# A change to a kernel

A Trainium2 kernel in Tile for eight cores. Each change is traced through the code before it is run; then its result is given, and at the end why.

## The inputs

From the reference program:

~~~python
kernel_name = 'mk_adj_resnorm_d2_adj_r2_a3da42'
~~~

The reference program's inputs, by name, type and shape, before any split over the cores:

~~~text
x: bfloat16 [4096, 64]
adj: bfloat16 [4096, 4096]
L0_gnn_W_gat: bfloat16 [64, 64]
L0_gnn_a_gat: bfloat16 [128, 1]
L0_gnn_w_ih_e: bfloat16 [192, 128]
L0_gnn_w_hh_e: bfloat16 [192, 64]
L0_gnn_b_ih_e: bfloat16 [192]
L0_gnn_b_hh_e: bfloat16 [192]
L0_gnn_w_ih_n: bfloat16 [192, 64]
L0_gnn_w_hh_n: bfloat16 [192, 64]
L0_gnn_b_ih_n: bfloat16 [192]
L0_gnn_b_hh_n: bfloat16 [192]
L1_gnn_t: bfloat16 [1]
~~~

## The kernel

This version passes the check below. Lines that stand in the diff are not repeated here, as marked.

~~~python
# ... lines 1 to 3 stand in the diff
BF = mybir.dt.bfloat16
F32 = mybir.dt.float32
ALU = mybir.AluOpType
ACT = mybir.ActivationFunctionType
NEG = 9000000000000000.0
# ... lines 9 to 247 stand in the diff
~~~

## The check

Each version is built for the chip and then run in the instruction-level simulator with its race detector on. The run must end, and the outputs must be finite and agree with the reference within bounds. A version can fail by a data race, a semaphore race, a deadlock, NaN or inf, wrong values, a read of memory that it has not written, or a refusal by the build. The simulator fills memory that was never written with NaN and refuses most reads of bytes that still belong to an earlier tile. Tile gives a tile its slot at its first write; tiles of one tag take their slots in the order in which the code first writes them, while other ready work may be reordered; a deadlock over slots is found when the kernel is built.

## Change 1, to the kernel above

~~~diff
--- before.py
+++ after.py
@@ -1,3 +1,4 @@
+import contextlib
 import concourse.bass as bass
 from concourse import mybir
 from concourse.masks import make_identity
@@ -9,239 +10,430 @@
 EPS = 1e-5
 NT = 4
 GROUPS = [list(range(8))]
+CHUNKS = {0: [(0, 8), (8, 16), (16, 24), (24, 32)], 1: [(0, 16), (16, 32)],
+          2: [(0, 16), (16, 32)], 3: [(0, 16), (16, 24), (24, 32)]}
+RELU_DVE = {(2, 1), (3, 0), (3, 1), (3, 2)}
 def input_shard_spec():
     return {"adj": (("core_a", "core_b", "hbm"), None)}
+class Op:
+    def __init__(self, eng, dur, due, deps, fn, take=None, give=None):
+        self.eng, self.dur, self.due, self.deps, self.fn = eng, dur, due, deps, fn
+        self.take, self.give, self.start, self.end = take, give, None, None
+class Graph:
+    def __init__(self):
+        self.ops = []
+    def add(self, eng, dur, due, deps, fn, **kw):
+        op = Op(eng, dur, due, [d for d in deps if d is not None], fn, **kw)
+        self.ops.append(op)
+        return op
+    def landed(self, at):
+        op = Op(None, 0, 0, [], None)
+        op.start, op.end = at, at
+        return op
+    def order(self, slots):
+        free, left, done = {}, list(self.ops), []
+        while left:
+            best = None
+            for i, op in enumerate(left):
+                if any(d.end is None for d in op.deps):
+                    continue
+                if op.take and slots[op.take] == 0:
+                    continue
+                at = free.get(op.eng, 0.0)
+                for d in op.deps:
+                    at = max(at, d.end + (0.0 if d.eng is None else 0.2 if d.eng == "PE" and op.eng != "PE" else 0.13))
+                key = (at, op.due, i)
+                if best is None or key < best[0]:
+                    best = (key, i, at)
+            _, i, at = best
+            op = left.pop(i)
+            op.start, op.end = at, at + op.dur
+            free[op.eng] = op.end
+            if op.take:
+                slots[op.take] -= 1
+            if op.give:
+                slots[op.give] += 1
+            done.append(op)
+        return sorted(done, key=lambda o: o.start)
 def kernel(tc, ins, outs):
     nc = tc.nc
     adj, x = ins["adj"], ins["x"]
     out = outs[0]
-    pid_g = nc.gpsimd.partition_id()
-    with (
-        tc.sbuf_pool(name="const", bufs=1) as cp,
-        tc.sbuf_pool(name="work", bufs=2) as wp,
-        tc.sbuf_pool(name="fn", bufs=3) as fp,
-        tc.psum_pool(name="pacc", bufs=2) as pap,
-        tc.psum_pool(name="pgate", bufs=2) as pgp,
-        tc.psum_pool(name="ptr", bufs=2) as ptp,
-        tc.psum_pool(name="pset", bufs=2) as psp,
-    ):
-        idb = cp.tile([128, 128], BF, name="idb")
+    E = mybir.EngineType
+    with contextlib.ExitStack() as stack:
+        cp = stack.enter_context(tc.sbuf_pool(name="const", bufs=1))
+        bp = stack.enter_context(tc.psum_pool(name="bank", bufs=1))
+        tp = stack.enter_context(tc.psum_pool(name="tr", bufs=2))
+        stack.enter_context(tc.manual_schedule(engines={E.PE, E.DVE, E.Activation, E.SP, E.Pool}))
+        def sb(name, shape, dt=F32):
+            return cp.tile(shape, dt, name=name)
+        aT = [sb(f"aT{t}", [128, 32, 128], BF) for t in range(NT)]
+        xq = sb("xq", [128, 32, 66], BF)
+        x_v = x[:, :].rearrange("(k p) f -> p k f", p=128)
+        wieT = sb("wieT", [128, 1, 192], BF)
+        for k0 in range(0, 32, 8):
+            nc.scalar.dma_start(out=xq[:, k0:k0 + 8, 0:64], in_=x_v[:, k0:k0 + 8, :])
+        for t in range(NT):
+            for c, (k0, k1) in enumerate(CHUNKS[t]):
+                nc.sync.dma_start_transpose(out=aT[t][:, k0:k1, :],
+                                            in_=adj[128 * t:128 * (t + 1), 128 * k0:128 * k1])
+                if (t, c) == (1, 0):
+                    nc.sync.dma_start_transpose(out=wieT[:], in_=ins["L0_gnn_w_ih_e"][:, :])
+        pid = nc.gpsimd.partition_id()
+        db = sb("db", [128, 4], BF)
+        nc.gpsimd.dma_start(out=db[:], in_=adj[:, :].flatten()[bass.ds(pid * 512, 512, 4097)]
+                            .rearrange("(t p) -> p t", p=128))
+        xo = sb("xo", [128, 4, 65], BF)
+        nc.gpsimd.dma_start(out=xo[:, :, 0:64],
+                            in_=x[bass.ds(pid * 512, 512), :].rearrange("(t p) f -> p t f", t=4))
+        idb = sb("idb", [128, 128], BF)
         make_identity(nc, idb[:])
-        nidb = cp.tile([128, 128], BF, name="nidb")
-        xq = cp.tile([128, 32, 66], BF, name="xq")
-        nc.gpsimd.memset(xq[:, :, 64:65], 1.0)
-        aT = [cp.tile([128, 32, 128], BF, name=f"aT{t}") for t in range(NT)]
-        x_v = x[:, :].rearrange("(k p) f -> p k f", p=128)
-        wieT = cp.tile([128, 1, 192], BF, name="wieT")
-        def load_a(t, k0, k1):
-            nc.sync.dma_start_transpose(out=aT[t][:, k0:k1, :],
-                                        in_=adj[128 * t:128 * (t + 1), 128 * k0:128 * k1])
-        def load_x(k0, k1):
-            nc.scalar.dma_start(out=xq[:, k0:k1, 0:64], in_=x_v[:, k0:k1, :])
-        for k0 in range(0, 32, 8):
-            load_a(0, k0, k0 + 8)
-            load_x(k0, k0 + 8)
-        load_a(1, 0, 16)
-        nc.sync.dma_start_transpose(out=wieT[:], in_=ins["L0_gnn_w_ih_e"][:, :])
-        load_a(1, 16, 32)
-        for t in range(2, NT):
-            load_a(t, 0, 16)
-            load_a(t, 16, 32)
-        x_own = cp.tile([128, 4, 64], BF, name="x_own")
-        nc.gpsimd.dma_start(out=x_own[:],
-                            in_=x[bass.ds(pid_g * 512, 512), :].rearrange("(t p) f -> p t f", t=4))
-        wnat = cp.tile([96, 3, 2, 64], BF, name="wnat")
+        wnat = sb("wnat", [96, 3, 2, 64], BF)
         for n, key in enumerate(("w_hh_e", "w_hh_n", "w_ih_n")):
-            nc.scalar.dma_start(out=wnat[:, n], in_=ins["L0_gnn_" + key][:, :].rearrange("(c p) f -> p c f", p=96))
-        wg = cp.tile([64, 64], BF, name="wg")
-        av = cp.tile([64, 2], BF, name="av")
-        nc.scalar.dma_start(out=wg[:], in_=ins["L0_gnn_W_gat"][:, :])
-        nc.scalar.dma_start(out=av[:], in_=ins["L0_gnn_a_gat"][:, :].rearrange("(c p) o -> p (c o)", p=64))
-        wh = cp.tile([66, 512], BF, name="wh")
-        nc.gpsimd.memset(wh[:], 0.0)
+            nc.gpsimd.dma_start(out=wnat[:, n], in_=ins["L0_gnn_" + key][:, :].rearrange("(c p) f -> p c f", p=96))
+        wg = sb("wg", [64, 64], BF)
+        av = sb("av", [64, 2], BF)
+        nc.gpsimd.dma_start(out=wg[:], in_=ins["L0_gnn_W_gat"][:, :])
+        nc.gpsimd.dma_start(out=av[:], in_=ins["L0_gnn_a_gat"][:, :].rearrange("(c p) o -> p (c o)", p=64))
+        wh = sb("wh", [66, 512], BF)
+        xT = sb("xT", [66, 4, 128], BF)
+        nhalf = sb("nhalf", [128, 1])
+        warm = sb("warm", [128, 128], BF)
+        wgT = sb("wgT", [64, 65], BF)
+        nc.vector.memset(warm[:], 0.0)
+        nc.vector.memset(xq[:, :, 64:65], 1.0)
+        nc.vector.memset(xo[:, :, 64:65], 1.0)
+        nc.vector.memset(wh[64:66, :], 0.0)
+        nc.vector.memset(xT[64:66, :, :], 1.0)
+        nc.vector.memset(nhalf[:], -0.5)
+        nc.vector.memset(wgT[:], 0.0)
         bias = {k: ins["L0_gnn_" + k][:].rearrange("(o f) -> o f", o=1)
                 for k in ("b_ih_e", "b_hh_e", "b_ih_n", "b_hh_n")}
-        nc.scalar.dma_start(out=wh[64:65, 0:192], in_=bias["b_ih_e"])
-        nc.scalar.dma_start(out=wh[64:65, 192:384], in_=bias["b_ih_n"])
-        nc.scalar.dma_start(out=wh[65:66, 0:128], in_=bias["b_hh_e"][:, 0:128])
-        nc.scalar.dma_start(out=wh[65:66, 192:320], in_=bias["b_hh_n"][:, 0:128])
-        nc.scalar.dma_start(out=wh[65:66, 384:448], in_=bias["b_hh_e"][:, 128:192])
-        nc.scalar.dma_start(out=wh[65:66, 448:512], in_=bias["b_hh_n"][:, 128:192])
-        nc.vector.tensor_scalar(nidb[:], idb[:], -1.0, None, ALU.mult)
-        nhalf = cp.tile([128, 1], F32, name="nhalf")
-        nc.gpsimd.memset(nhalf[:], -0.5)
-        xT = cp.tile([66, 4, 128], BF, name="xT")
-        nc.gpsimd.memset(xT[64:66, :, :], 1.0)
-        xo1 = cp.tile([128, 4, 65], BF, name="xo1")
-        xo2 = cp.tile([128, 4, 65], BF, name="xo2")
-        nc.gpsimd.memset(xo1[:, :, 64:65], 1.0)
-        nc.gpsimd.memset(xo2[:, :, 64:65], -1.0)
-        nc.gpsimd.tensor_copy(xo1[:, :, 0:64], x_own[:])
-        nc.gpsimd.tensor_copy(xo2[:, :, 0:64], x_own[:])
-        mine = cp.tile([128, 4, 64], BF, name="mine")
-        every = cp.tile([128, 4, 8, 64], BF, name="every")
-        wc = cp.tile([64, 192], BF, name="wc")
-        uu = cp.tile([128, 195], F32, name="uu")
-        def setup():
-            pw = psp.tile([64, 3, 2, 96], BF, name="pw")
+        nc.gpsimd.dma_start(out=wh[64:65, 0:192], in_=bias["b_ih_e"])
+        nc.gpsimd.dma_start(out=wh[64:65, 192:384], in_=bias["b_ih_n"])
+        nc.gpsimd.dma_start(out=wh[65:66, 0:128], in_=bias["b_hh_e"][:, 0:128])
+        nc.gpsimd.dma_start(out=wh[65:66, 192:320], in_=bias["b_hh_n"][:, 0:128])
+        nc.gpsimd.dma_start(out=wh[65:66, 384:448], in_=bias["b_hh_e"][:, 128:192])
+        nc.gpsimd.dma_start(out=wh[65:66, 448:512], in_=bias["b_hh_n"][:, 128:192])
+        tl = sb("tl", [128, 1])
+        nc.scalar.activation(tl[:], nhalf[:], ACT.Tanh)
+        B = [bp.tile([128, 512], F32, name=f"B{i}") for i in range(6)]
+        for i in range(26):
+            nc.tensor.matmul(B[5][:, 0:128], warm[:], warm[:], start=(i == 0), stop=(i == 25),
+                             skip_group_check=True)
+        g = Graph()
+        V, S, P, G = "DVE", "ACT", "PE", "POOL"
+        def dv(n, mode=1, ptr=0):
+            return (66 + n / mode) / 960 + 0.061 * ptr
+        def ac(n, psum=True):
+            return (n + (60 if psum else 112)) / 1200
+        def pe(n):
+            return n / 1950 + 0.01
+        l_d, l_x, l_w, l_b = (g.landed(v) for v in (12.0, 12.8, 15.0, 20.5))
+        df = sb("df", [128, 4])
+        dh = sb("dh", [128, 4])
+        cf = sb("cf", [128, 4, 4])
+        xcb = sb("xcb", [128, 4, 2, 65], BF)
+        xcf = sb("xcf", [128, 4, 2, 64])
+        idf = sb("idf", [128, 128])
+        o_df = g.add(V, dv(4), 12, [l_d], lambda: nc.vector.tensor_copy(df[:], db[:]))
+        o_c = [g.add(V, dv(4), 12, [l_d], fn) for fn in (
+            lambda: nc.vector.tensor_scalar(cf[:, :, 0], db[:], 0.0, -1.0, ALU.is_gt, ALU.mult),
+            lambda: nc.vector.tensor_scalar(cf[:, :, 1], db[:], 0.0, -1.0, ALU.is_lt, ALU.mult),
+            lambda: nc.vector.tensor_scalar(cf[:, :, 2], db[:], -1.0, 0.0, ALU.mult, ALU.min),
+            lambda: nc.vector.tensor_scalar(cf[:, :, 3], db[:], -1.0, None, ALU.mult),
+        )]
+        o_dh = g.add(V, dv(4), 28, [l_d], lambda: nc.vector.tensor_scalar(dh[:], db[:], 0.5, None, ALU.mult))
+        o_idf = g.add(V, dv(128), 13, [], lambda: nc.vector.tensor_copy(idf[:], idb[:]))
+        o_xcb = g.add(V, dv(520), 13, [l_x] + o_c, lambda: nc.vector.tensor_tensor(
+            xcb[:], xo[:].unsqueeze(2).to_broadcast([128, 4, 2, 65]),
+            cf[:, :, 0:2].unsqueeze(3).to_broadcast([128, 4, 2, 65]), ALU.mult))
+        o_xcf = g.add(V, dv(512), 13, [l_x] + o_c, lambda: nc.vector.tensor_tensor(
+            xcf[:], xo[:, :, 0:64].unsqueeze(2).to_broadcast([128, 4, 2, 64]),
+            cf[:, :, 2:4].unsqueeze(3).to_broadcast([128, 4, 2, 64]), ALU.mult))
+        winT = sb("winT", [64, 192], BF)
+        wc = sb("wc", [64, 192], BF)
+        uu = sb("uu", [128, 195])
+        nab = sb("nab", [64, 2, 128], BF)
+        pt = {}
+        def tr(key, shape, dt=BF):
+            pt[key] = tp.tile(shape, dt, name="tr")
+            return pt[key]
+        def f_w():
+            pw = tr("w", [64, 3, 2, 96])
             for n in range(3):
                 for c in range(2):
                     nc.tensor.transpose(pw[:, n, c, :], wnat[:, n, c, :], idb[0:96, 0:96])
-            pw3 = pw[:].rearrange("p n c f -> p n (c f)")
-            nc.vector.tensor_copy(wh[0:64, 0:384].rearrange("p (n f) -> p n f", n=2)[:, :, 0:128], pw3[:, 0:2, 0:128])
-            nc.vector.tensor_copy(wh[0:64, 384:512].rearrange("p (n f) -> p n f", n=2), pw3[:, 0:2, 128:192])
-            winT = cp.tile([64, 192], BF, name="winT")
-            nc.vector.tensor_copy(winT[:], pw3[:, 2, :])
-            px = psp.tile([64, 5, 128], BF, name="pw")
+        o_w = g.add(P, pe(576), 15, [l_w], f_w, take="tr")
+        def pw3():
+            return pt["w"][:].rearrange("p n c f -> p n (c f)")
+        o_wh = [g.add(S, ac(256), 16, [o_w], lambda: nc.scalar.copy(
+                    wh[0:64, 0:384].rearrange("p (n f) -> p n f", n=2)[:, :, 0:128], pw3()[:, 0:2, 0:128])),
+                g.add(S, ac(128), 16, [o_w], lambda: nc.scalar.copy(
+                    wh[0:64, 384:512].rearrange("p (n f) -> p n f", n=2), pw3()[:, 0:2, 128:192]))]
+        o_winT = g.add(S, ac(192), 16, [o_w] + o_wh, lambda: nc.scalar.copy(winT[:], pw3()[:, 2, :]), give="tr")
+        def f_x():
+            px = tr("x", [64, 5, 128])
             for s in range(4):
-                nc.tensor.transpose(px[:, s, :], x_own[:, s, :], idb[:])
+                nc.tensor.transpose(px[:, s, :], xo[:, s, 0:64], idb[:])
             nc.tensor.transpose(px[:, 4, 0:64], wg[:], idb[0:64, 0:64])
-            nc.vector.tensor_copy(xT[0:64, :, :], px[:, 0:4, :])
-            wgT = cp.tile([64, 65], BF, name="wgT")
-            nc.gpsimd.memset(wgT[:], 0.0)
-            nc.vector.tensor_copy(wgT[:, 0:64], px[:, 4, 0:64])
-            pc = psp.tile([128, 512], F32, name="pw")
-            nc.tensor.matmul(pc[0:64, 0:192], wgT[:, 0:64], winT[:], start=True, stop=True)
-            nc.vector.tensor_copy(wc[:], pc[0:64, 0:192])
-            nab = cp.tile([64, 2, 128], BF, name="nab")
-            nc.vector.tensor_scalar(nab[:], av[:].unsqueeze(2).to_broadcast([64, 2, 128]), -1.0, None, ALU.mult)
-            pu = psp.tile([128, 512], F32, name="pw")
+        o_x = g.add(P, pe(576), 15, [l_x, l_w], f_x, take="tr")
+        o_xT = g.add(S, ac(512), 16, [o_x], lambda: nc.scalar.copy(xT[0:64, :, :], pt["x"][:, 0:4, :]))
+        o_wgT = g.add(S, ac(64), 16, [o_x, o_xT], lambda: nc.scalar.copy(wgT[:, 0:64], pt["x"][:, 4, 0:64]), give="tr")
+        o_pc = g.add(P, pe(192), 17, [o_wgT, o_winT], lambda: nc.tensor.matmul(
+            tr("c", [64, 192], F32)[:], wgT[:, 0:64], winT[:], start=True, stop=True), take="tr")
+        o_wc = g.add(S, ac(192), 17, [o_pc], lambda: nc.scalar.copy(wc[:], pt["c"][:]), give="tr")
+        o_nab = g.add(V, dv(256), 16, [l_w], lambda: nc.vector.tensor_scalar(
+            nab[:], av[:].unsqueeze(2).to_broadcast([64, 2, 128]), -1.0, None, ALU.mult))
+        def f_u():
+            pu = tr("u", [128, 195], F32)
             for s in range(3):
                 nc.tensor.matmul(pu[:, 65 * s:65 * (s + 1)], nab[:, s % 2, :], wgT[:], start=True, stop=True,
                                  skip_group_check=True)
-            nc.vector.tensor_copy(uu[:], pu[:, 0:195])
+        o_u = g.add(P, pe(195), 17, [o_wgT, o_nab], f_u, take="tr")
+        o_uu = g.add(S, ac(195), 17, [o_u], lambda: nc.scalar.copy(uu[:], pt["u"][:]), give="tr")
         LO = (0, 65, 130, 194)
         WD = (65, 65, 64, 64)
-        def stream(t):
-            acc = pap.tile([128, 260], F32, name="acc")
-            a = aT[t]
-            first = True
-            for u in range(2):
-                ks = slice(16 * u, 16 * u + 16)
-                mp = fp.tile([128, 16, 128], BF, name="mp")
-                mn = fp.tile([128, 16, 128], BF, name="mn")
-                rl = fp.tile([128, 16, 128], BF, name="rl")
-                nh = 2 if t == 0 else 1
-                for h in range(nh):
-                    w = 16 // nh
-                    o = slice(w * h, w * h + w)
-                    i = slice(16 * u + w * h, 16 * u + w * h + w)
-                    nc.vector.tensor_scalar(mp[:, o, :], a[:, i, :], 0.0, None, ALU.is_gt)
-                    nc.vector.tensor_scalar(mn[:, o, :], a[:, i, :], 0.0, None, ALU.is_lt)
-                    nc.scalar.activation(rl[:, o, :], a[:, i, :], ACT.Relu)
-                for k in range(16):
-                    for f, src in enumerate((mp, mn, rl, a)):
-                        kk = 16 * u + k if f == 3 else k
-                        nc.tensor.matmul(acc[:, LO[f]:LO[f] + WD[f]], src[:, kk, :], xq[:, 16 * u + k, 0:WD[f]],
-                                         start=first, stop=False, skip_group_check=True)
-                        first = False
-            nf = fp.tile([128, 4, 128], BF, name="nf")
-            nc.gpsimd.tensor_tensor(nf[:, 3, :], a[:, bass.ds(pid_g * 4 + t, 1), :].rearrange("p k i -> p (k i)"),
-                                    nidb[:], ALU.mult)
-            nc.gpsimd.tensor_scalar(nf[:, 0, :], nf[:, 3, :], 0.0, -1.0, ALU.is_lt, ALU.mult)
-            nc.gpsimd.tensor_scalar(nf[:, 1, :], nf[:, 3, :], 0.0, -1.0, ALU.is_gt, ALU.mult)
-            nc.gpsimd.tensor_scalar(nf[:, 2, :], nf[:, 3, :], 0.0, None, ALU.min)
-            for f in range(4):
-                w = WD[f] if f < 3 else 65
-                nc.tensor.matmul(acc[:, LO[f]:LO[f] + w], nf[:, f, :], (xo1 if f < 3 else xo2)[:, t, 0:w],
-                                 start=False, stop=(f == 3), skip_group_check=True)
-            return acc
-        def tail(t, acc):
-            pg = pgp.tile([128, 512], F32, name="pg")
-            nc.tensor.matmul(pg[:], xT[:, t, :], wh[:], start=True, stop=False, skip_group_check=True)
-            pn = acc[:, 0:130].rearrange("p (c f) -> p c f", c=2)
+        bank = {0: (0, 0, 0, 0), 1: (1, 1, 1, 1), 2: (2, 2, 2, 2), 3: (0, 0, 1, 4)}
+        pgb = {0: 3, 1: 4, 2: 5, 3: 3}
+        acc_free = {}
+        def acc(t, f):
+            return B[bank[t][f]][:, LO[f]:LO[f] + WD[f]]
+        land = {}
+        at = {0: (11.8, 14.3, 15.3, 16.3), 1: (18.3, 20.4), 2: (22.3, 24.3), 3: (26.3, 27.4, 28.6)}
+        for t in range(NT):
+            for c in range(len(CHUNKS[t])):
+                land[t, c] = g.landed(at[t][c])
+        x_land = [g.landed(v) for v in (12.0, 13.0, 13.7, 14.4)]
+        clock = [12.5]
+        fn = {}
+        main = {}
+        def masks(t, c):
+            k0, k1 = CHUNKS[t][c]
+            n = (k1 - k0) * 128
+            for f, nm in enumerate(("mp", "mn", "rl")):
+                fn[f, t, c] = sb(f"{nm}{t}_{c}", [128, k1 - k0, 128], BF)
+            src = aT[t][:, k0:k1, :]
+            due = clock[0] - 1.5
+            fn["mp", t, c] = g.add(V, dv(n, 4), due, [land[t, c]], lambda: nc.vector.tensor_scalar(
+                fn[0, t, c][:], src, 0.0, None, ALU.is_gt))
+            fn["mn", t, c] = g.add(V, dv(n, 4), due, [land[t, c]], lambda: nc.vector.tensor_scalar(
+                fn[1, t, c][:], src, 0.0, None, ALU.is_lt))
+            if (t, c) in RELU_DVE:
+                fn["rl", t, c] = g.add(V, dv(n, 4), due + 0.3, [land[t, c]], lambda: nc.vector.tensor_scalar(
+                    fn[2, t, c][:], src, 0.0, None, ALU.max))
+            else:
+                fn["rl", t, c] = g.add(S, ac(n, False), due - 0.5, [land[t, c]], lambda: nc.scalar.activation(
+                    fn[2, t, c][:], src, ACT.Relu))
+        def products(t, c, f, first):
+            k0, k1 = CHUNKS[t][c]
+            dep = [land[t, c]] if f == 3 else [fn[("mp", "mn", "rl")[f], t, c]]
+            for h in range(k0, k1, 8):
+                def go(h=h):
+                    for k in range(h, h + 8):
+                        lhsT = aT[t][:, k, :] if f == 3 else fn[f, t, c][:, k - k0, :]
+                        nc.tensor.matmul(acc(t, f), lhsT, xq[:, k, 0:WD[f]], start=False, stop=False,
+                                         skip_group_check=True)
+                main.setdefault((t, f), []).append(
+                    g.add(P, pe(8 * WD[f]), clock[0], dep + [x_land[h // 8], first[f]], go))
+                clock[0] += pe(8 * WD[f])
+        def corrections(t, deps):
+            w = (E.PE,)
+            b = bank[t]
+            def go_b():
+                nc.tensor.matmul(B[b[0]][:, 0:130], idb[:], xcb[:, t].rearrange("p c f -> p (c f)"),
+                                 start=True, stop=False, skip_group_check=True)
+            pb = g.add(P, pe(130), clock[0], [o_xcb] + deps[b[0]], go_b)
+            if b[2] == b[3]:
+                def go_f():
+                    nc.tensor.matmul(B[b[2]][:, 130:258], idf[:], xcf[:, t].rearrange("p c f -> p (c f)"),
+                                     start=False, stop=False, skip_group_check=True)
+                pf = g.add(P, pe(512), clock[0], [o_xcf, o_idf, pb], go_f)
+                return [pb, pb, pf, pf]
+            pr = []
+            for f in (2, 3):
+                def go_1(f=f):
+                    nc.tensor.matmul(acc(t, f), idf[:], xcf[:, t, f - 2, :], start=True, stop=False,
+                                     skip_group_check=True)
+                pr.append(g.add(P, pe(256), clock[0], [o_xcf, o_idf] + deps[b[f]], go_1))
+            return [pb, pb] + pr
+        mine = sb("mine", [128, 4, 64], BF)
+        every = sb("every", [128, 4, 8, 64], BF)
+        def tail(t, end, readers):
+            last = t == NT - 1
+            w = {}
+            def W(name, shape, dt=F32):
+                w[name] = sb(f"{name}{t}", shape, dt)
+                return w[name]
+            pg = B[pgb[t]]
+            pn = B[bank[t][0]][:, 0:130].rearrange("p (c f) -> p c f", c=2)
+            accP = B[bank[t][0]][:, 0:130]
             cnt = pn[:, :, 64]
-            s_b = wp.tile([128, 2, 64], BF, name="s_b")
-            nc.scalar.copy(s_b[:], pn[:, :, 0:64])
-            pst = ptp.tile([128, 128], BF, name="pst")
-            nc.tensor.transpose(pst[:], s_b[:].rearrange("p c f -> p (c f)"), idb[:])
-            sT = wp.tile([128, 128], BF, name="sT")
-            nc.scalar.copy(sT[:], pst[:])
-            nc.tensor.matmul(pg[:, 0:192], sT[:], wieT[:, 0, :], start=False, stop=False, skip_group_check=True)
-            fe = wp.tile([128, 2], F32, name="fe")
-            jk = wp.tile([128, 130], F32, name="jk")
+            x_t = xo[:, t, 0:64]
+            A = {}
+            def op(name, eng, dur, before, deps, fnc, **kw):
+                A[name] = g.add(eng, dur, end - before, [A.get(d, None) if isinstance(d, str) else d for d in deps],
+                                fnc, **kw)
+            PN = main[t, 0] + main[t, 1]
+            RA = main[t, 2] + main[t, 3]
+            if not last:
+                PN = PN + RA
+            op("pgx", P, pe(512), 6.5, [o_xT, l_b, l_w] + o_wh + readers.get(pgb[t], []), lambda: nc.tensor.matmul(
+                pg[:], xT[:, t, :], wh[:], start=True, stop=False, skip_group_check=True))
+            s_b = W("s_b", [128, 2, 64], BF)
+            op("s_b", S, ac(128), 6.5, PN, lambda: nc.scalar.copy(s_b[:], pn[:, :, 0:64]))
+            sT = W("sT", [128, 128], BF)
+            op("T1", P, pe(128), 6.2, ["s_b"], lambda: nc.tensor.transpose(
+                tr(("s", t), [128, 128])[:], s_b[:].rearrange("p c f -> p (c f)"), idb[:]), take="tr")
+            op("sT", S, ac(128), 6.0, ["T1"], lambda: nc.scalar.copy(sT[:], pt["s", t][:]), give="tr")
+            op("gs", P, pe(192), 5.8, ["sT", "pgx"], lambda: nc.tensor.matmul(
+                pg[:, 0:192], sT[:], wieT[:, 0, :], start=False, stop=False, skip_group_check=True))
+            fe = W("fe", [128, 2])
+            jk = [W(f"jk{c}_", [128, 130]) for c in range(2)]
             for c in range(2):
-                nc.vector.scalar_tensor_tensor(jk[:], acc[:, 0:130], 1.0, uu[:, 65 * c:65 * c + 130],
-                                               ALU.mult, ALU.mult, accum_out=fe[:, c:c + 1])
-            ng = wp.tile([128, 2], F32, name="ng")
-            nc.vector.tensor_scalar(ng[:], cnt, 0.0, NEG, ALU.is_le, ALU.mult)
-            fl2 = wp.tile([128, 2], F32, name="fl2")
-            nc.vector.scalar_tensor_tensor(fl2[:], fe[:], 0.2, fe[:], ALU.mult, ALU.min)
-            fk = wp.tile([128, 2], F32, name="fk")
-            nc.vector.tensor_tensor(fk[:], fl2[:], ng[:], ALU.add)
-            mx = wp.tile([128, 1], F32, name="mx")
-            nc.vector.scalar_tensor_tensor(mx[:], fk[:, 0:1], NEG, fk[:, 1:2], ALU.min, ALU.min)
-            ex = wp.tile([128, 3], F32, name="ex")
-            nc.scalar.activation(ex[:, 1:3], fk[:], ACT.Exp, bias=mx[:], scale=-1.0)
-            den = wp.tile([128, 1], F32, name="den")
-            jk2 = wp.tile([128, 2], F32, name="jk2")
-            nc.vector.scalar_tensor_tensor(jk2[:], cnt, 1.0, ex[:, 1:3], ALU.max, ALU.mult, accum_out=den[:])
-            nc.vector.tensor_tensor(ex[:, 0:1], ex[:, 1:2], ex[:, 2:3], ALU.subtract)
-            ri = wp.tile([128, 1], F32, name="ri")
-            nc.vector.reciprocal(ri[:], den[:])
-            ww = wp.tile([128, 3], F32, name="ww")
-            nc.vector.tensor_scalar(ww[:], ex[:], ri[:], None, ALU.mult)
-            g1 = wp.tile([128, 64], F32, name="g1")
-            nc.vector.tensor_scalar(g1[:], acc[:, 130:194], ww[:, 0:1], None, ALU.mult)
-            gb = wp.tile([128, 64], BF, name="gb")
-            nc.vector.scalar_tensor_tensor(gb[:], acc[:, 194:258], ww[:, 2:3], g1[:], ALU.mult, ALU.add)
-            dv = wp.tile([128, 1], F32, name="dv")
-            nc.vector.tensor_copy(dv[:], acc[:, 258:259])
-            pgt = ptp.tile([64, 128], BF, name="pst")
-            nc.tensor.transpose(pgt[:], gb[:], idb[:])
-            gT = wp.tile([64, 128], BF, name="gT")
-            nc.scalar.copy(gT[:], pgt[:])
-            nc.tensor.matmul(pg[:, 192:384], gT[:], wc[:], start=False, stop=True, skip_group_check=True)
+                op(f"f{c}", V, dv(130), 6.6, PN + [o_uu], lambda c=c: nc.vector.scalar_tensor_tensor(
+                    jk[c][:], accP, 1.0, uu[:, 65 * c:65 * c + 130], ALU.mult, ALU.mult, accum_out=fe[:, c:c + 1]))
+            ng, fl2, fk = W("ng", [128, 2]), W("fl2", [128, 2]), W("fk", [128, 2])
+            op("ng", V, dv(2), 6.4, PN, lambda: nc.vector.tensor_scalar(ng[:], cnt, 0.0, NEG, ALU.is_le, ALU.mult))
+            op("fl2", V, dv(2), 6.2, ["f0", "f1"], lambda: nc.vector.scalar_tensor_tensor(
+                fl2[:], fe[:], 0.2, fe[:], ALU.mult, ALU.min))
+            op("fk", V, dv(2), 6.0, ["fl2", "ng"], lambda: nc.vector.tensor_tensor(fk[:], fl2[:], ng[:], ALU.add))
+            mx = W("mx", [128, 1])
+            op("mx", V, dv(2), 5.8, ["fk"], lambda: nc.vector.scalar_tensor_tensor(
+                mx[:], fk[:, 0:1], NEG, fk[:, 1:2], ALU.min, ALU.min))
+            ex = W("ex", [128, 3])
+            op("ex", S, ac(2), 5.6, ["mx"], lambda: nc.scalar.activation(
+                ex[:, 1:3], fk[:], ACT.Exp, bias=mx[:], scale=-1.0))
+            den, jk2, ri, ww = W("den", [128, 1]), W("jk2", [128, 2]), W("ri", [128, 1]), W("ww", [128, 3])
+            op("den", V, dv(2), 5.3, ["ex"], lambda: nc.vector.scalar_tensor_tensor(
+                jk2[:], cnt, 1.0, ex[:, 1:3], ALU.max, ALU.mult, accum_out=den[:]))
+            op("exd", V, dv(2), 5.3, ["ex"], lambda: nc.vector.tensor_tensor(
+                ex[:, 0:1], ex[:, 1:2], ex[:, 2:3], ALU.subtract))
+            op("ri", V, dv(1), 5.1, ["den"], lambda: nc.vector.reciprocal(ri[:], den[:]))
+            op("ww", V, dv(3, 1, 1), 4.9, ["ri", "exd"], lambda: nc.vector.tensor_scalar(
+                ww[:], ex[:], ri[:], None, ALU.mult))
+            g1, gb = W("g1", [128, 64]), W("gb", [128, 64], BF)
+            op("g1", S, ac(64), 4.7, ["ww"] + main[t, 2], lambda: nc.scalar.activation(
+                g1[:], acc(t, 2), ACT.Copy, scale=ww[:, 0:1]))
+            op("gb", V, dv(64, 1, 1), 4.5, ["g1"] + main[t, 3], lambda: nc.vector.scalar_tensor_tensor(
+                gb[:], acc(t, 3), ww[:, 2:3], g1[:], ALU.mult, ALU.add))
+            gT = W("gT", [64, 128], BF)
+            op("T2", P, pe(128), 4.2, ["gb"], lambda: nc.tensor.transpose(
+                tr(("g", t), [64, 128])[:], gb[:], idb[:]), take="tr")
+            op("gT", S, ac(128), 4.0, ["T2"], lambda: nc.scalar.copy(gT[:], pt["g", t][:]), give="tr")
+            th, t1, npre, nn = (W(n, [128, 2, s]) for n, s in (("th", 128), ("t1", 64), ("npre", 64), ("nn", 64)))
             pg2 = pg[:, 0:384].rearrange("p (a f) -> p a f", a=2)
-            th = wp.tile([128, 2, 128], F32, name="th")
-            nc.scalar.activation(th[:], pg2[:, :, 0:128], ACT.Tanh, scale=0.5)
-            t1 = wp.tile([128, 2, 64], F32, name="t1")
-            nc.vector.scalar_tensor_tensor(t1[:], th[:, :, 0:64], 1.0,
-                                           pg[:, 384:512].rearrange("p (a f) -> p a f", a=2), ALU.add, ALU.mult)
-            npre = wp.tile([128, 2, 64], F32, name="npre")
-            nc.vector.scalar_tensor_tensor(npre[:], t1[:], 0.5, pg2[:, :, 128:192], ALU.mult, ALU.add)
-            nn = wp.tile([128, 2, 64], F32, name="nn")
-            nc.scalar.activation(nn[:], npre[:], ACT.Tanh)
-            dn = wp.tile([128, 2, 64], F32, name="dn")
-            nc.vector.tensor_tensor(dn[:], x_own[:, t, :].unsqueeze(1).to_broadcast([128, 2, 64]), nn[:], ALU.subtract)
-            zd = wp.tile([128, 2, 64], F32, name="zd")
-            nc.vector.scalar_tensor_tensor(zd[:], th[:, :, 64:128], 1.0, dn[:], ALU.add, ALU.mult)
-            s1 = wp.tile([128, 2, 64], F32, name="s1")
-            nc.vector.scalar_tensor_tensor(s1[:], zd[:], 0.5, nn[:], ALU.mult, ALU.add)
-            s2 = wp.tile([128, 64], F32, name="s2")
-            nc.vector.tensor_tensor(s2[:], s1[:, 0, :], s1[:, 1, :], ALU.add)
-            y = wp.tile([128, 64], F32, name="y")
-            nc.vector.scalar_tensor_tensor(y[:], s2[:], dv[:], x_own[:, t, :], ALU.mult, ALU.add)
-            st = wp.tile([128, 6], F32, name="st")
-            nc.vector.bn_stats(st[:], y[:])
-            mv = wp.tile([128, 2], F32, name="mv")
-            nc.vector.bn_aggr(mv[:], st[:])
-            qv = wp.tile([128, 1], F32, name="qv")
-            nc.vector.tensor_scalar(qv[:], mv[:, 1:2], (0.81 + EPS) / 0.81, EPS * EPS / 0.81, ALU.mult, ALU.add)
-            rs = wp.tile([128, 1], F32, name="rs")
-            nc.gpsimd.tensor_tensor(rs[:], qv[:], nhalf[:], ALU.pow)
-            nc.vector.tensor_scalar(mine[:, t, :], y[:], mv[:, 0:1], rs[:], ALU.subtract, ALU.mult)
-        accs = {0: stream(0)}
-        setup()
-        for t in range(1, NT):
-            accs[t] = stream(t)
-            tail(t - 1, accs[t - 1])
-        for n, src in enumerate([aT[t][:, k, 127:128] for t in range(NT) for k in ((7, 15, 23, 31) if t == 0 else (15, 31))]
-                                + [wieT[:, 0, 191:192]]):
-            nc.gpsimd.tensor_copy(every[:, 0, 0, n:n + 1], src)
-        tail(NT - 1, accs[NT - 1])
+            pgh = pg[:, 384:512].rearrange("p (a f) -> p a f", a=2)
+            dn, zd, s1 = (W(n, [128, 2, 64]) for n in ("dn", "zd", "s1"))
+            y = W("y", [128, 64])
+            def gru(a, b, sfx, deps, due):
+                s, n = slice(a, b), b - a
+                op("th" + sfx, S, ac(128 * n), due, deps, lambda: nc.scalar.activation(
+                    th[:, s, :], pg2[:, s, 0:128], ACT.Tanh, scale=0.5))
+                op("t1" + sfx, V, dv(64 * n), due - 0.4, ["th" + sfx], lambda: nc.vector.scalar_tensor_tensor(
+                    t1[:, s, :], th[:, s, 0:64], 1.0, pgh[:, s, :], ALU.add, ALU.mult))
+                op("np" + sfx, V, dv(64 * n), due - 0.7, ["t1" + sfx], lambda: nc.vector.scalar_tensor_tensor(
+                    npre[:, s, :], t1[:, s, :], 0.5, pg2[:, s, 128:192], ALU.mult, ALU.add))
+                op("nn" + sfx, S, ac(64 * n, False), due - 1.0, ["np" + sfx], lambda: nc.scalar.activation(
+                    nn[:, s, :], npre[:, s, :], ACT.Tanh))
+            def blend(a, b, sfx, due, pool=False):
+                s, n = slice(a, b), b - a
+                if pool:
+                    op("dn" + sfx, G, 0.4, due, ["nn" + sfx, l_x], lambda: nc.gpsimd.tensor_tensor(
+                        dn[:, s, :], x_t.unsqueeze(1).to_broadcast([128, n, 64]), nn[:, s, :], ALU.subtract))
+                else:
+                    op("dn" + sfx, V, dv(64 * n), due, ["nn" + sfx, l_x], lambda: nc.vector.tensor_tensor(
+                        dn[:, s, :], x_t.unsqueeze(1).to_broadcast([128, n, 64]), nn[:, s, :], ALU.subtract))
+                op("zd" + sfx, V, dv(64 * n), due - 0.3, ["dn" + sfx], lambda: nc.vector.scalar_tensor_tensor(
+                    zd[:, s, :], th[:, s, 64:128], 1.0, dn[:, s, :], ALU.add, ALU.mult))
+                op("s1" + sfx, V, dv(64 * n), due - 0.6, ["zd" + sfx], lambda: nc.vector.scalar_tensor_tensor(
+                    s1[:, s, :], zd[:, s, :], 0.5, nn[:, s, :], ALU.mult, ALU.add))
+            if not last:
+                op("gg", P, pe(192), 3.7, ["gT", "gs", o_wc], lambda: nc.tensor.matmul(
+                    pg[:, 192:384], gT[:], wc[:], start=False, stop=True, skip_group_check=True))
+                gru(0, 2, "", ["gg"], 3.4)
+                blend(0, 2, "", 2.2)
+                s2 = W("s2", [128, 64])
+                op("s2", V, dv(64), 1.4, ["s1"], lambda: nc.vector.tensor_tensor(
+                    s2[:], s1[:, 0, :], s1[:, 1, :], ALU.add))
+                op("y", V, dv(64, 1, 1), 1.2, ["s2", o_df], lambda: nc.vector.scalar_tensor_tensor(
+                    y[:], s2[:], df[:, t:t + 1], x_t, ALU.mult, ALU.add))
+            else:
+                gru(0, 1, "e", ["gs"], 5.6)
+                blend(0, 1, "e", 4.4)
+                xe, xd, omd, zx, base, mm = (W(n, [128, 64]) for n in ("xe", "xd", "omd", "zx", "base", "mm"))
+                op("xe", V, dv(64, 1, 1), 3.6, ["s1e", o_df], lambda: nc.vector.scalar_tensor_tensor(
+                    xe[:], s1[:, 0, :], df[:, t:t + 1], x_t, ALU.mult, ALU.add))
+                op("xd", V, dv(64, 1, 1), 5.0, [o_dh, l_x], lambda: nc.vector.tensor_scalar(
+                    xd[:], x_t, dh[:, t:t + 1], None, ALU.mult))
+                op("gg", P, pe(192), 3.7, ["gT", "gs", "npe", o_wc], lambda: nc.tensor.matmul(
+                    pg[:, 192:384], gT[:], wc[:], start=False, stop=True, skip_group_check=True))
+                gru(1, 2, "n", ["gg"], 3.4)
+                op("omd", V, dv(64, 1, 1), 2.95, ["thn", o_dh], lambda: nc.vector.tensor_scalar(
+                    omd[:], th[:, 1, 64:128], 1.0, dh[:, t:t + 1], ALU.subtract, ALU.mult))
+                op("zx", V, dv(64), 2.5, ["thn", "xd"], lambda: nc.vector.scalar_tensor_tensor(
+                    zx[:], th[:, 1, 64:128], 1.0, xd[:], ALU.add, ALU.mult))
+                op("base", V, dv(64), 2.4, ["zx", "xe"], lambda: nc.vector.tensor_tensor(
+                    base[:], zx[:], xe[:], ALU.add))
+                op("mm", V, dv(64), 2.0, ["nnn", "omd"], lambda: nc.vector.tensor_tensor(
+                    mm[:], omd[:], nn[:, 1, :], ALU.mult))
+                op("y", V, dv(64), 1.6, ["mm", "base"], lambda: nc.vector.tensor_tensor(
+                    y[:], base[:], mm[:], ALU.subtract))
+            st, mv, qv, rs = W("st", [128, 6]), W("mv", [128, 2]), W("qv", [128, 1]), W("rs", [128, 1])
+            op("st", V, dv(64), 1.2, ["y"], lambda: nc.vector.bn_stats(st[:], y[:]))
+            op("mv", V, dv(8), 1.0, ["st"], lambda: nc.vector.bn_aggr(mv[:], st[:]))
+            op("qv", V, dv(1), 0.8, ["mv"], lambda: nc.vector.tensor_scalar(
+                qv[:], mv[:, 1:2], (0.81 + EPS) / 0.81, EPS * EPS / 0.81, ALU.mult, ALU.add))
+            op("rs", G, 0.505, 0.6, ["qv"], lambda: nc.gpsimd.tensor_tensor(rs[:], qv[:], nhalf[:], ALU.pow))
+            op("out", V, dv(64, 1, 2), 0.0, ["rs"], lambda: nc.vector.tensor_scalar(
+                mine[:, t, :], y[:], mv[:, 0:1], rs[:], ALU.subtract, ALU.mult))
+            return A
+        FREE = {b: [] for b in range(6)}
+        tails = {}
+        for t in range(NT):
+            first = corrections(t, FREE)
+            for c in range(len(CHUNKS[t])):
+                if t < NT - 1:
+                    masks(t, c)
+                    for f in (3, 0, 1, 2):
+                        products(t, c, f, first)
+                else:
+                    masks(t, c)
+            if t == NT - 1:
+                for fs in ((0, 1), (2,), (3,)):
+                    for c in range(len(CHUNKS[t])):
+                        for f in fs:
+                            products(t, c, f, first)
+            end = clock[0] + (6.5, 6.5, 7.5, 4.7)[t]
+            tails[t] = A = tail(t, end, FREE)
+            FREE[bank[t][0]] = [A[n] for n in ("s_b", "f0", "f1", "ng", "den", "g1", "gb")]
+            FREE[pgb[t]] = [A[n] for n in (("npe", "npn") if t == NT - 1 else ("np", "th", "t1"))]
+        marks = []
+        for t in range(NT):
+            for c, (k0, k1) in enumerate(CHUNKS[t]):
+                marks.append((aT[t][:, k1 - 1, 127:128], land[t, c]))
+        marks.append((wieT[:, 0, 191:192], land[1, 0]))
+        m_ops = [g.add(G, 0.124, 0.0, [lnd], lambda n=n, s=s: nc.gpsimd.tensor_copy(every[:, 0, 0, n:n + 1], s))
+                 for n, (s, lnd) in enumerate(marks)]
+        hold = {}
+        def enter():
+            hold["cc"] = stack.enter_context(
+                tc.collective(replica_groups=GROUPS, shared_outs=[every[:]], sems=NT))
+        o_cc = g.add(G, 0.1, 0.0, m_ops, enter)
+        ready = g.add("X", 2.5, 0.0, [o_cc], lambda: None)
         out_v = out[:, :].rearrange("(r t p) f -> t p r f", r=8, t=4)
-        pieces = [(0, 3), (3, 4)]
-        with tc.collective(replica_groups=GROUPS, shared_outs=[every[:]], sems=len(pieces)) as cc:
-            incs = []
-            for n, (a, b) in enumerate(pieces):
-                for t in range(a, b):
-                    inc = cc.remote_dma_broadcast_einops(every[:, t], mine[:, t, :], remote_sem=cc.sems[n],
-                                                         repeat="R p f -> S p R f")
-                    if t == a:
-                        incs.append(0)
-                    incs[-1] += inc
-            for n, (a, b) in enumerate(pieces):
-                cc.wait_inc(cc.sems[n], incs[n], acquire=[every[:, t] for t in range(a, b)])
+        def send(t):
+            cc = hold["cc"]
+            inc = cc.remote_dma_broadcast_einops(every[:, t], mine[:, t, :], remote_sem=cc.sems[t],
+                                                 repeat="R p f -> S p R f")
+            cc.wait_inc(cc.sems[t], inc, acquire=[every[:, t]])
+            nc.sync.dma_start(out=out_v[t], in_=every[:, t])
+        prev = None
         for t in range(NT):
-            nc.sync.dma_start(out=out_v[t], in_=every[:, t])
+            prev = g.add(G, 0.1, 100.0 + t, [tails[t]["out"], ready, prev], lambda t=t: send(t))
+        order = g.order({"tr": 2})
+        if False:
+            for o in order:
+                print(o.eng, o.start, o.end)
+        for op in order:
+            op.fn()
~~~

### Trace

1. The hunks, in the diff's order.
 - Top: `contextlib`, the tables `CHUNKS` and `RELU_DVE`, and the classes `Op` and `Graph` (a Python list scheduler with `take`/`give` counts for tag "tr").
 - Pools: one SBUF pool with bufs=1. PSUM has six tiles `B0`..`B5` plus tag "tr" with bufs=2. `manual_schedule` covers all engines.
 - Loads: `aT`, `xq` and `wieT` as before. New are `db` (the adjacency diagonal) and `xo` (own rows plus a ones column). Weights and biases move to the Pool queue.
 - Memsets move to VectorE: `warm`, `xq`, `xo`, `wh[64:66, :]`, `xT[64:66]`, `nhalf`, `wgT`. A warm-up of 26 matmuls goes into `B5`.
 - Setup ops: `cf`, `xcb`, `xcf`, `idf`, then `f_w`, `f_x`, `wc`, `nab`, `uu`.
 - Streams: masks per chunk, products with `start=False`, diagonal corrections in front.
 - Tail: per-tile SBUF names, with a split GRU for t=3.
 - End: marks, the collective, four sends with four semaphores, stores inside it.

2. PSUM space. `B0`..`B5` have six names, one bank each (512 × 4 = 2048 B). Tag "tr" has largest tile [64, 5, 128] BF, 1280 B, so one bank times two. The total is 8 of 8 banks.

3. SBUF space. `aT` is 32768 B, the masks 3 × 8192 × 4 = 98304 B, `xq` 4224 B, `every` 4096 B. Each tail set is about 7 KB, the last a little over 8 KB. The sum is near 175 KB, well under about 208 KiB. Closed.

4. Diagonal address. Local row r has its diagonal at r·4096 + pid·512 + r = pid·512 + r·4097, and `bass.ds(pid * 512, 512, 4097)` is that sequence. For pid=7 the last element is 3584 + 511·4097 = 2097151, the last of 512·4096. In bounds.

5. Correction values. `cf[...,0]` is −(d>0), `cf[...,1]` is −(d<0), `cf[...,2]` is min(−d, 0) = −relu(d), and `cf[...,3]` is −d. Each cancels the diagonal term of its own mask product. `xcb` has width 65, and its count column comes from the ones in `xo[:, :, 64:65]`, memset on VectorE. The values agree.

6. Does the order of start flags lose a correction? For t=0 `go_b` has `start=True` on `B0` columns 0:130 and clears the bits of the bank. `go_f` depends on `pb`, has `start=False`, finds clear bits in 130:258 and overwrites. Products depend on `first[f]`, so they add afterwards. For t=3, f=2 goes to `B1` and f=3 to `B4`, each opened with `start=True` by its own correction. The Trainium skill's PSUM page says a first matmul clears a bank's bits and that later ones add where bits are set. Closed.

7. Bank reuse. `B0` at t=3 waits for `FREE[0]`: `s_b, f0, f1, ng, den, g1, gb` of tail 0. `B1` waits for the same readers of tail 1. `B4` waits for `np, th, t1` of tail 1, which were its gate readers. The gate bank `B3` at t=3 takes `readers.get(3)`, the readers of tail 0. `B5` held the warm-up and is reopened by `pgx` of t=2 with `start=True`. No reader is missing.

8. Tag "tr". `f_w` and `f_x` take two slots. "c" depends on `o_wgT` and `o_winT`, the last readers of both. "u" depends on `o_wgT`. `order` gates a take on the count but not on the time of the give, and then sorts by start, so a take could be emitted ahead of the give it used. Would that form a cycle? By data the waiting reader, for instance `o_wc`, needs only the matmul "c", issued earlier on TensorE, so no loop appears in the data dependencies. How the builder handles an inverted emission is not printed. This stays a small risk.

9. Split GRU at t=3. `gg` depends on `npe`, so the write to `B3` comes after `the`, `t1e` and `npe` have read it. The read before `stop=True` is a partial-sum read in mid-group, which the Trainium skill's PSUM page allows when synchronised. Closed.

10. Who writes `wh` before `pgx` reads it? The removed line was `nc.gpsimd.memset(wh[:], 0.0)`, which covered [66, 512]. The new line is `nc.vector.memset(wh[64:66, :], 0.0)`, two partitions only. The bias DMAs write rows 64 and 65 only. Rows 0:64 are written by `o_wh` alone:
 - the first copy writes `wh[0:64, 0:384]`, viewed as n=2 groups of 192, columns `[:, :, 0:128]`, which is 0:128 and 192:320;
 - the second writes `wh[0:64, 384:512]`.
 Rows 0:64 in columns 128:192 and 320:384 have no writer.

11. Does anything read those bytes? `pgx` is `nc.tensor.matmul(pg[:], xT[:, t, :], wh[:], start=True, ...)`. The moving operand is all 66 rows by all 512 columns. So at t=0 output columns 128:192 and 320:384 contract over 64 rows of never-written memory. These columns are not spare: `pg2[:, :, 128:192]` feeds `npre`, and later `gs` and `gg` add into them. In the old kernel the full memset supplied the zeros there. No other line names `wh` in rows 0:64. This holds on every schedule and core.

12. The same question for other narrowed memsets. `xT` rows 0:64 are filled by `o_xT`, and 64:66 by memset. `wgT` is fully memset, then columns 0:64 are copied. `xq` column 65 is unwritten, but reads stop at `WD[f]` ≤ 65. `xo` is complete over 65 columns. `uu` is complete: three writes of 65 to `pu` make 195, and one copy takes them all. `ex[:, 0:1]` is written by `exd` before `ww`. `warm` is memset. Only `wh` has the hole.

13. Collective. There are 11 chunk marks plus one for `wieT`, 12 columns of the 64 in `every[:, 0, 0, :]`, all before `enter`. Each send has its own `cc.sems[t]`, one increment and one wait, and stores follow the acquire of `every[:, t]`. `prev` chains them. No shared-count problem shows.

14. Weighing. The hole in `wh` comes first and is certain: the first gate matmul reads rows 0:64, columns 128:192 and 320:384, before anything has written them. The slot inversion in "tr" is only possible and shows no cycle. NaN in the outputs would follow from the same read, since the fill is NaN, but the read itself is the earlier event. The forecast is failure by a read of unwritten memory, with a report worded as NaN the nearest alternative.

Verdict before the run: it reads memory that it has not written, or goes out of bounds (chance of passing: 3 in 100).

### Result

The version read memory that it had not written, or went out of bounds.

~~~text
concourse.bass_interp.WorkerFailure: Worker process crashed during simulation: 1 (exit code 1), 2 (exit code 1), 3 (exit code 1), 4 (exit code 1), 5 (exit code 1), 6 (exit code 1), 7 (exit code 1), 8 (exit code 1)
Worker 1 raised RuntimeError: Attempt to read data for sbuf tensor wh_146 (id: 18) accessed memory that's partially uninitialized
(The other workers' errors are in this exception's `raised`, and on stderr.)
~~~

## Trying a fix

Steps 10 and 11 of the trace already found this fault. The message's `wh` is the stationary-weight table that `pgx` reads whole, and its partially uninitialized bytes are rows 0:64, columns 128:192 and 320:384. The narrowed `memset` of `wh[64:66, :]` set it off; covering the tile restores the zeros.

~~~diff
--- before.py
+++ after.py
@@ -104,5 +104,5 @@
         nc.vector.memset(xq[:, :, 64:65], 1.0)
         nc.vector.memset(xo[:, :, 64:65], 1.0)
-        nc.vector.memset(wh[64:66, :], 0.0)
+        nc.vector.memset(wh[:], 0.0)
         nc.vector.memset(xT[64:66, :, :], 1.0)
         nc.vector.memset(nhalf[:], -0.5)
~~~

The memset now writes all 66 rows and 512 columns before the bias DMAs and the two `o_wh` copies, so `pgx` finds zeros in both gaps and only `gs` and `gg` add to them. It stays on VectorE and takes no space. What remains is what the first fault hid: tail work emitted after the collective is entered. It shows no cycle, so a pass is more likely than not. Chance of passing: 77 in 100.

The patched version passed the check.

The run confirms that the zeros missing from `wh` were the only fault that this check met; the patched version was not run on a chip. The patch cures it and keeps the memset on VectorE, giving up only the narrowing of that one line. Zeroing the two gaps alone was another option. The try calls `wh` a "stationary-weight table"; in `pgx` it is the moving operand, and `xT[:, t, :]` is the stationary one. Its words that "only `gs` and `gg` add to them" are also wrong: they add to columns of `pg`, not to the gaps in `wh`, and `pgx` itself puts the input biases from row 64 of `wh` into those columns.

## Why change 1 failed

A matmul reads every row and column of the operand it is given, and the check fails most reads of bytes that nothing has written, this one among them. That rule comes from the check. Before the change, `nc.gpsimd.memset(wh[:], 0.0)` supplied the zeros, which are wanted values.

A chip would be harmed too (not run): the matmul contracts all 66 rows, so leftover bytes, if nonzero, would enter columns of `pg` that `npre` reads.

The trace in hindsight. The forecast was right. Step 10 decided it by listing every writer of `wh`, and step 11 by matching the gap to the full read in `pgx`; both recount correctly.

Step 13 is false in "one increment and one wait": each push adds 2 to every receiver's semaphore per sender, 16 in all (32 for a Shared destination), and `cc.wait_inc` executes no wait by default; it makes later uses of `every[:, t]` wait.

Step 8 left open how the builder treats a "tr" take emitted early. The failing version reached the simulator, so its build had found no deadlock over slots, and the patched version passes with those lines unchanged.

Step 1 is false in saying that `aT` loads as before: `CHUNKS` splits the load of `aT[3]` into three parts, where the old kernel used two. This has no part in the fault.

To carry over. When a whole-tile memset is narrowed to a few partitions, list every remaining writer by row and column and compare the union with the widest read, here all of `wh[:]` in a matmul.
